# A change to a kernel

A Trainium2 kernel in raw Bass. Each change is traced through the code before it is run; then its result is given, and at the end why.

## The inputs

The reference program's inputs, by name, type and shape:

~~~text
L0_attn_x: float32 [1, 4096, 256]
L0_attn_Wq: float32 [256, 256]
L0_attn_bq: float32 [256]
L0_attn_Wk: float32 [2, 256, 256]
L0_attn_bk: float32 [2, 256]
L0_attn_Wv: float32 [2, 256, 256]
L0_attn_bv: float32 [2, 256]
L0_attn_Wo: float32 [256, 256]
L0_attn_bo: float32 [256]
L0_attn_ln_g: float32 [256]
L0_attn_ln_b: float32 [256]
L0_ffn_gate_w: float32 [256, 8]
L0_ffn_bias: float32 [8]
L0_ffn_up_w: float32 [8, 256, 1024]
L0_ffn_up_b: float32 [8, 1024]
L0_ffn_down_w: float32 [8, 1024, 256]
L0_ffn_down_b: float32 [8, 256]
L0_ffn_sw_up: float32 [256, 1024]
L0_ffn_sb_up: float32 [1024]
L0_ffn_sw_down: float32 [1024, 256]
L0_ffn_sb_down: float32 [256]
L0_c: float32 [1, 256]
L0_wmod: float32 [256, 1536]
~~~

## The kernel

This version passes the check below. Parts that the changes do not touch are left out, as marked.

~~~python
from contextlib import ExitStack
import concourse.bass as bass
from concourse import mybir
ALU = mybir.AluOpType
ACT = mybir.ActivationFunctionType
F32 = mybir.dt.float32
F32R = mybir.dt.float32r
BF16 = mybir.dt.bfloat16
U32 = mybir.dt.uint32
I32 = mybir.dt.int32
AX = mybir.AxisListType
P = 128
N, C = 4096, 256
NT = N // P
TG = 4
NG = NT // TG
CK = C // P
HEADS, D = 16, 16
KV = 2
E, TOPK = 8, 2
INNER = 4 * C
MK = INNER // P
# ... lines 23 to 25 left out
ETL = ET + 1
# ... lines 27 to 32 left out
HALF = 512
# ... lines 34 to 45 left out
def adaln_block(nc, x, Wq, bq, Wk, bk, Wv, bv, Wo, bo, ln_g, ln_b, gate_w, gate_b, up_w, up_b,
                down_w, down_b, sw_up, sb_up, sw_down, sb_down, c, wmod, hs, shd, out):
    f32 = lambda ap: ap.bitcast(F32)
    ctx = ExitStack()
    sem = lambda name: ctx.enter_context(nc.semaphore(name))
    sx = nc.dram_tensor("shared_part", (N, 2 * C), F32, kind="Internal").ap()
    sx_half = sx.rearrange("n (a c) -> (n a) c", c=C)
    x_v = x[0].rearrange("(p t) c -> p t c", t=NT)
    shd_v = sx[:, 0:C].rearrange("(p t) c -> p t c", t=NT)
# ... lines 55 to 87 left out
    sbd_row = keep("sbd_row", [P, C], F32)
# ... lines 89 to 96 left out
    etab = keep("etab", [P, ETL], I32)
# ... lines 98 to 100 left out
    ntab = keep("ntab", [P, ETL], I32)
# ... lines 102 to 106 left out
    sd = att("sd", [P, 2, MK, C], F32R)
# ... lines 108 to 111 left out
    sbu = att("sbu", [P, MK], F32)
# ... lines 113 to 118 left out
    qT = att("qT", [P, CK, NT * P], F32)
# ... lines 120 to 123 left out
    bk_row = p1w("bk_row", [P, KV * C], F32)
# ... lines 125 to 136 left out
    bn0 = p1w("bn0", [P, NT, 6], F32)
    b1 = Map(nc, p1w.at)
    late_at = b1.at
    hT = b1("hT", [P, 2, 2, CK, HALF], F32R)
# ... lines 141 to 151 left out
    ub_raw = b1("ub_raw", [E * MK, P], F32)
    hole = [Map(nc, q_at + (k * NT * P + NT * P // 2) * 4) for k in range(CK)]
# ... lines 154 to 157 left out
    assert hole[0].at <= q_at + NT * P * 4 and hole[1].at <= q_at + 2 * NT * P * 4
    sraw = Map(nc, SRAW)("sraw", [P, 2, CK, INNER], F32)
    sq_a = Map(nc, SRAW)("sq_a", [P, TG, CK, HALF], F32)
    b2 = Map(nc, after_q)
    q5 = b2("q5", [P, CK, HALF], F32)
    sq_c = b2("sq_c", [P, CK, HALF], F32)
# ... lines 164 to 183 left out
    ld_c, ld_ma, ld_mb, ld_b, ld_row, ld_sh, ld_v = [sem(n) for n in (
        "ld_c", "ld_ma", "ld_mb", "ld_b", "ld_row", "ld_sh", "ld_v")]
# ... lines 186 to 188 left out
    (consts, c_silu, c_spread, mod_mm, mod_ok, wt_mm, wa_ok, w_hi1, w_lo1, kb_mm, kb_ok, qb_mm, qb_ok, pool0,
     x_stat, x_mv, rs_ok, v_mm, v_raw, v_eye, v_done, vb_mm, vb_cp, row_mm, row_cp, wo_mm, wo_cp, wo_ga, wo_ln, wo_hi,
     bo_mm, bo_cp, ub_mm, ub_cp, lnb_ok) = [sem(n) for n in (
        "consts", "c_silu", "c_spread", "mod_mm", "mod_ok", "wt_mm", "wa_ok", "w_hi1", "w_lo1", "kb_mm", "kb_ok",
# ... lines 193 to 201 left out
    later = lambda g, n: not isinstance(g, int) or g >= n
# ... lines 203 to 207 left out
    with ExitStack() as mem, nc.Block() as block:
        psG = mem.enter_context(nc.psum_tensor("psG", [P, 4, HALF], F32))
        psR = mem.enter_context(nc.psum_tensor("psR", [P, 2, HALF], F32))
        psT = mem.enter_context(nc.psum_tensor("psT", [P, 2, HALF], F32))
        @block.sync
        def _(sp):
            ctx.enter_context(nc.allow_non_contiguous_dma(reason="short vectors, a channel per partition"))
# ... lines 215 to 218 left out
            sp.dma_start(bk_row[:], bk.rearrange("k c -> (k c)").partition_broadcast(P)).then_inc(ld_b, 16)
            sp.dma_start(bq_col[:], bq.rearrange("(k p) -> p k", p=P)).then_inc(ld_b, 16)
# ... lines 221 to 227 left out
            for dst, src in (
                (bv_row[:], bv.rearrange("k c -> (k c)").partition_broadcast(P)),
                (bo_row[:], bo.partition_broadcast(P)), (sbd_row[:], sb_down.partition_broadcast(P)),
# ... lines 231 to 243 left out
            sp.dma_start(sraw[:, 1].rearrange("p k n -> p (k n)").rearrange("p (k n) -> p k n", k=MK),
                         sw_down.rearrange("(k p) n -> p k n", p=P)).then_inc(ld_sh, 16)
        @block.gpsimd
        def _(pool):
            step = [0]
            def link(ins):
                step[0] += 1
                ins.then_inc(pool0, 1)
# ... lines 252 to 263 left out
            for k in range(CK):
                ins = nc.gpsimd.affine_select(out=eye2[:, k], in_=eye2[:, k], compare_op=ALU.not_equal, fill=1.0,
                                              base=P * k, pattern=[[-1, C]], channel_multiplier=1)
            link(ins)
# ... lines 268 to 285 left out
            link(nc.gpsimd.iota(idt[:], [[1, NT]], base=0, channel_multiplier=NT))
            link(nc.gpsimd.iota(idb[:, :, 0:1], [[1, NT], [0, 1]], base=BIG, channel_multiplier=NT,
                                allow_small_or_imprecise_dtypes=True))
            link(nc.gpsimd.iota(idb[:, :, 1:2], [[2, NT], [0, 1]], base=1, channel_multiplier=2 * NT,
# ... lines 290 to 298 left out
            nc.gpsimd.tensor_scalar(sbd_row[:], sbd_row[:], 0.1, None, ALU.mult)
# ... lines 300 to 319 left out
            nc.gpsimd.tensor_tensor(woA[:], woA[:], gate_a[:].unsqueeze(1).broadcast_to([P, CK, C]), ALU.mult
# ... lines 321 to 327 left out
            def split(n):
# ... lines 329 to 331 left out
                w = (su[:, :, k, at],
                     sd[:, :, k * MK // 2:(k + 1) * MK // 2].rearrange("p b m n -> p b (m n)")[:, :, at])[a]
# ... lines 334 to 345 left out
        def _(act):
# ... lines 347 to 386 left out
            def query(g, o):
                act.wait_ge(q_mm, CK * g + o + 1)
                nc.scalar.activation(qT[:, o, HALF * g:HALF * g + HALF], psR[:, o], ACT.Silu,
# ... lines 390 to 399 left out
            def scale_values():
                for i in range(KV):
                    act.wait_ge(v_eye, i + 1)
                    for k in range(CK):
                        nc.scalar.activation(wv[:, k, i * C:(i + 1) * C], wA[:, 3 + i, k], ACT.Copy,
                                             scale=s_col[:, k:k + 1]).then_inc(v_done, 1)
            def output():
# ... lines 407 to 411 left out
                nc.scalar.copy(ubias[:], psG[:, 2, 0:E * MK]).then_inc(ub_cp, 1)
                act.wait_ge(bo_mm, 1)
                nc.scalar.copy(bo_s[:], psG[:, 3, 0:C]).then_inc(bo_cp, 1)
            def project():
                act.wait_ge(wo_ga, 1)
                for k in range(CK):
                    nc.scalar.activation(woA[:, k], woA[:, k], ACT.Copy, scale=lng_col[:, k:k + 1]).then_inc(wo_ln, 1)
                act.wait_ge(wo_ln, CK)
                nc.scalar.copy(wo[:, 0], woA[:]).then_inc(wo_hi, 1)
            def square(g):
                act.wait_ge(q_silu, CK * g + CK)
                nc.scalar.activation(square_of(g), qT[:, :, HALF * g:HALF * g + HALF], ACT.Square, bias=expo[:, 0, 0:1]
                                     ).then_inc(sq_ok, 1)
            for g in range(NG):
# ... lines 426 to 432 left out
                    values()
                if g + 1 < NG:
                    high(g + 1, 0)
# ... lines 436 to 450 stand in the diff
            act.wait_ge(k_mm, TG * NG)
            nc.scalar.activation(q5[:], qT[:, :, 0:HALF], ACT.Identity, bias=expo[:, 0, 0:1]).then_inc(q_pre, 1)
            square(1)
# ... lines 454 to 460 left out
            nc.scalar.copy(GT[:, 2:4].rearrange("p j k n -> p (j k n)"), psR[:, 1]).then_inc(g_tc, 1)
# ... lines 462 to 464 left out
        def _(pe):
# ... lines 466 to 479 left out
            def turn(g, k):
                pe.wait_ge(xn_ok, TG * g + TG)
                if g:
                    pe.wait_ge(lo1, 2 * g - 1 + k)
                for t in range(TG):
                    mm = nc.tensor.transpose(psT[:, k, t * P:(t + 1) * P], xn[:, g % XR, t, k * P:(k + 1) * P], ident[:])
                mm.then_inc(tp1, 1)
            pe.wait_ge(consts, 1)
# ... lines 488 to 495 stand in the diff
                for k in range(CK):
# ... lines 497 to 502 stand in the diff
                    for k in range(CK):
                        mm = nc.tensor.matmul(psG[:, 0, 8 + o:9 + o], wA[:, 2, k, o * P:(o + 1) * P], sa_col[:, k:k + 1],
                                              start=(k == 0), stop=(k == CK - 1))
                mm.then_inc(qb_mm, 1)
            def keys(g, t):
# ... lines 508 to 511 left out
                if g == 0 and t == 1:
                    pe.wait_ge(kb_ok, 1)
                if t >= 2:
                    pe.wait_ge(k_ev, TG * g + t - 1)
                elif g > LATER:
                    pe.wait_ge(k_ev, TG * (g - 1) + t + 3)
                elif g:
                    pe.wait_ge(q_silu, CK * (g - 1) + t + 1)
                n = 0
                for k in range(CK):
                    for a, b in ((0, 0), (0, 1), (1, 0)):
                        mm = nc.tensor.matmul(psR[:, t % 2], hT[:, g % 2, a, k, t * P:(t + 1) * P],
# ... lines 524 to 526 left out
            def queries(g, o):
# ... lines 528 to 531 left out
                for k in range(CK):
                    for a, b in ((0, 0), (0, 1), (1, 0)):
                        mm = nc.tensor.matmul(psR[:, o], wq[:, b, k, o * P:(o + 1) * P], hT[:, g % 2, a, k],
# ... lines 535 to 543 left out
            def rows():
# ... lines 545 to 548 left out
                for i in range(2):
                    for k in range(CK):
                        mm = nc.tensor.matmul(psG[:, 3 * i], c_rows[:, k], mw_b[:, k, i * HALF:(i + 1) * HALF],
# ... lines 552 to 557 left out
            def output():
# ... lines 559 to 562 left out
                nc.tensor.transpose(psG[:, 2, 0:E * MK], ub_raw[:], ident[0:E * MK, 0:E * MK]).then_inc(ub_mm, 1)
# ... lines 564 to 575 left out
            for g in range(NG - 1):
# ... lines 577 to 589 left out
                turn(g + 1, 0)
                turn(g + 1, 1)
# ... lines 592 to 625 left out
            for j in range(4):
                pe.wait_ge(g_cp, 4)
                for k in range(CK):
                    at = (j % 2) * C + k * P
                    mm = nc.tensor.transpose((psT[:, 0], psR[:, 1])[j // 2][:, at:at + P], Gs[:, j, k * P:(k + 1) * P],
# ... lines 631 to 636 left out
            for j in range(4):
                kv, hf = j // 2, j % 2
                for k in range(CK):
                    at = kv * C + hf * P
                    mm = nc.tensor.matmul(psR[:, 0, j * P:(j + 1) * P], GT[:, j, k], wv[:, k, at:at + P],
# ... lines 642 to 645 left out
        def _(dve):
# ... lines 647 to 667 left out
            nc.vector.tensor_copy(c_rows[:], c_act[:].unsqueeze(2).broadcast_to([P, CK, P])).then_inc(c_spread, 1)
# ... lines 669 to 674 left out
            nc.vector.tensor_copy(sa_rows[:], psG[:, 0, 0:CK].unsqueeze(2).broadcast_to([P, CK, P])).then_inc(mod_ok, 1)
            weight(2)
            rest(0)
            rest(1)
            def low(g, k):
# ... lines 680 to 691 stand in the diff
                if f:
                    dve.wait_ge(g_mm, TG * (f - 1) + t + 1)
                nc.vector.scalar_tensor_tensor(
                    kn[:, t].rearrange("p (h d) -> p h d", d=D),
                    ks[:, t].rearrange("p (h d) -> p h d", d=D), 0.5,
                    kinv[:, t].unsqueeze(2).broadcast_to([P, KV * HEADS, D]), ALU.add, ALU.mult
                ).then_inc(k_n, 1)
            flat = lambda t: t[:].rearrange("p t h -> p (t h)")
            def body(g, more):
                def evac(t):
# ... lines 702 to 704 left out
                    nc.vector.tensor_tensor(kraw[:, t % 2], psR[:, t % 2], bk_row[:], ALU.add).then_inc(k_ev, 1)
# ... lines 706 to 710 left out
                def link(ins):
                    n[0] += 1
                    ins.then_inc(k_inv, 1)
# ... lines 714 to 718 left out
                if not g:
# ... lines 720 to 725 left out
                    nc.vector.tensor_copy(lnb_rows[:], lnb_col[:].unsqueeze(2).broadcast_to([P, CK, P])
# ... lines 727 to 736 left out
                elif more:
# ... lines 738 to 773 left out
            def chain(ins):
                nn[0] += 1
                ins.then_inc(rq_ok, 1)
# ... lines 777 to 790 left out
            for j in range(4):
                kv, hf = j // 2, j % 2
                nc.vector.scalar_tensor_tensor(sts[:, j], bv_row[:, kv * C + hf * P:kv * C + hf * P + P],
                                               Gs[:, j, C:C + 1], psR[:, 0, j * P:(j + 1) * P],
# ... lines 795 to 808 left out
    zT = b2("zT", [P, 2, CK, HALF], F32R)
    z2 = b2("z2", [P, TG, C], F32)
    lgT = z2[0:E, 0:HALF // C].rearrange("e a c -> e (a c)")
    assert b2.at <= late_at, (b2.at, late_at)
    b2 = Map(nc, late_at)
    gf = b2("gf", [P, 2, HALF], F32)
    ghi = b2("ghi", [P, 3, HALF], F32R)
    glo = b2("glo", [P, 3, HALF], F32R)
# ... lines 817 to 820 left out
    h2T = b2("h2T", [P, 2, 2, CK, HALF], F32R)
    sh = b2("sh", [P, TG, C], F32)
# ... lines 823 to 836 left out
    io_k = b2("io_k", [P, E, NT // 2], F32)
# ... lines 838 to 848 left out
    tcmp = gej[:].rearrange("p j e -> p (j e)")[:, 0:E * NT // 2].rearrange("p (e t) -> p e t", e=E)
# ... lines 850 to 856 left out
    raw_dn = raw("raw_dn", [P, MK, C], F32)
# ... lines 858 to 860 left out
    wdn = [m(f"wdn{i}", [P, 2, MK, C], F32R) for i, m in enumerate((slot0, slot1))]
    assert b2.at <= SRAW, (b2.at, SRAW)
    tb_c, tb_d, tb_pool, tab_ok, pad_st, db_in, up_in, dn_in, w_hi, w_ok = [sem(n) for n in (
        "tb_c", "tb_d", "tb_pool", "tab_ok", "pad_st", "db_in", "up_in", "dn_in", "w_hi", "w_ok")]
# ... lines 865 to 871 left out
    assert bx.at <= x_at + NT * C * 4
    h_in = [sem(f"h_in{i}") for i in range(2)]
    m_in = [sem(f"m_in{i}") for i in range(2)]
    def entry(eng, table, j, most):
        return eng.value_load(table[0:1, bass.ds(j, 1)], min_val=0, max_val=most)
# ... lines 877 to 879 left out
        sp.dma_start(meta[:, u], hs[bass.ds(row, TR), C:ROW].rearrange("(h p) c -> p h c", p=P)).then_inc(m_in[u], 16)
    up_v = up_w.rearrange("e (k p) n -> e p k n", p=P)
    down_v = down_w.rearrange("e (k p) n -> e p k n", p=P)
# ... lines 883 to 905 stand in the diff
             "scat", "u_mm", "u_g", "u_hi", "u_lo", "d_mm", "sh_ev", "sh_st", "x_st", "zero_st")
    (o_mm, o_ev, stat2, self2, rse2, rstd2, zo_ok, tz_mm, tz_hi,
     tz_lo, xb_ok, a_mm, x_ev, z2_ok, h2_set, h2_ok, th_mm, th_hi, th_lo, gt_row, gt_cp, gt_mm, gt_ev, gt_sc, rt_dve, rt_oh,
     rt_mm, pos_ok, scat, u_mm, u_g, u_hi, u_lo, d_mm, sh_ev, sh_st, x_st, zero_st) = [sem(n) for n in names]
    def staggered(eng, body):
# ... lines 911 to 913 left out
        with eng.Fori(1, NG // 2 - 1) as i:
            body(2 * i + 1, 1, True, True)
            body(2 * i + 2, 0, True, True)
        body(NG - 1, 1, True, True)
        body(NG, 0, False, True)
    PASSES = ((0, 0), (0, 1), (1, 0))
    with ExitStack() as mem, nc.Block() as block:
        psU = mem.enter_context(nc.psum_tensor("psU", [P, 2, HALF], F32))
        psY = mem.enter_context(nc.psum_tensor("psY", [P, 2, HALF], F32))
        psZ = mem.enter_context(nc.psum_tensor("psZ", [P, 2, HALF], F32))
        psO = mem.enter_context(nc.psum_tensor("psO", [P, HALF], F32))
        psM = mem.enter_context(nc.psum_tensor("psM", [P, HALF], F32))
        GATE, RANK, TOTAL = 64, 96, 128
        @block.tensor
        def _(pe):
            def body(g, q, att_on, ffn_on):
# ... lines 930 to 939 left out
                def queries(n, o):
                    s = 0
                    for k in range(CK):
                        for a, b in PASSES:
                            mm = nc.tensor.matmul((psU, psY)[n - LATER][:, o], wq[:, b, k, o * P:(o + 1) * P],
# ... lines 945 to 947 left out
                def outs(h):
                    if not h:
                        pe.wait_ge(q_pre, g + 1)
                    if later(g, 1) or h:
# ... lines 952 to 958 left out
                def turn_z(k):
                    pe.wait_ge(zo_ok, TG * g + TG)
                    if later(g, 1):
# ... lines 962 to 978 left out
                def turn_h(k):
                    pe.wait_ge(h2_ok, TG * g + TG)
                    pe.wait_ge(tz_lo, 2 * g + 1 + k)
                    for t in range(TG):
                        mm = nc.tensor.transpose(psZ[:, k, t * P:(t + 1) * P], h2[:, q, t, k * P:(k + 1) * P], ident[:])
                    mm.then_inc(th_mm, 1)
                def gate():
                    pe.wait_ge(th_lo, 2 * f + 2)
                    if later(f, 1):
                        pe.wait_ge(u_g, MK * f)
# ... lines 989 to 1005 left out
                def rank():
                    pe.wait_ge(rt_oh, f + 1)
                    nc.tensor.matmul(psM[:, RANK:RANK + TG * E], tri[:], ohb[:].rearrange("p t e -> p (t e)"),
                                     start=True, stop=False, skip_group_check=True)
                    for t in range(TG - 1):
                        n = TG - 1 - t
                        nc.tensor.matmul(psM[:, RANK + (t + 1) * E:RANK + TG * E].rearrange("p (t e) -> p t e", e=E),
                                         one_b[:], ohb[:, t:t + 1].broadcast_to([P, n, E]), start=False,
                                         stop=(t == TG - 2), skip_group_check=True)
                    for t in range(TG):
                        mm = nc.tensor.matmul(psM[:, TOTAL:TOTAL + E], one_b[:], ohb[:, t], start=(t == 0),
                                              stop=(t == TG - 1))
                    mm.then_inc(rt_mm, 1)
                def up(m):
                    if later(f, 1) or m >= 2:
                        pe.wait_ge(u_g, MK * f + m - 1)
                    if m == 0:
                        pe.wait_ge(th_lo, 2 * f + 2)
                    n = 0
                    for k in range(CK):
                        for a, b in PASSES:
                            mm = nc.tensor.matmul(psU[:, m % 2], su[:, b, k, m * P:(m + 1) * P], h2T[:, r, a, k],
                                                  start=(n == 0), stop=(n == 5))
                            n += 1
                    mm.then_inc(u_mm, 1)
                def down(m):
                    pe.wait_ge(u_lo, MK * f + m + 1)
                    if m == 0 and later(f, 1):
                        pe.wait_ge(sh_ev, 2 * f)
                    for t in range(TG):
                        for n, (a, b) in enumerate(PASSES):
                            lhs = (ghi, glo)[a][:, m % 3, t * P:(t + 1) * P]
                            mm = nc.tensor.matmul(psY[:, t // 2, (t % 2) * C:(t % 2 + 1) * C], lhs, sd[:, b, m],
                                                  start=(m == 0 and t % 2 == 0 and n == 0),
                                                  stop=(m == MK - 1 and n == 2), skip_group_check=True)
                    mm.then_inc(d_mm, 1)
                def chunk(m):
                    if ffn_on:
                        if m < MK:
                            up(m)
                        if m >= 2:
                            down(m - 2)
                if att_on:
# ... lines 1049 to 1051 left out
                chunk(0)
                if ffn_on:
                    turn_gate()
# ... lines 1055 to 1072 stand in the diff
                if att_on:
                    turn_z(0)
                    turn_z(1)
                if first:
                    queries(LATER, 1)
                if ffn_on:
                    down(2)
                if att_on:
# ... lines 1081 to 1083 left out
                chunk(5)
                if att_on:
                    attend(1)
                if ffn_on and att_on:
                    rank()
                chunk(6)
                chunk(7)
# ... lines 1091 to 1094 left out
                if att_on:
                    turn_h(0)
                    turn_h(1)
                chunk(8)
                chunk(9)
# ... lines 1100 to 1103 left out
        def _(act):
            def body(g, q, att_on, ffn_on):
# ... lines 1106 to 1109 left out
                def gelu(m):
                    act.wait_ge(u_mm, MK * f + m + 1)
                    if later(f, 1) or m >= 2:
                        act.wait_ge(u_lo, MK * f + m - 1)
                    nc.scalar.activation(gf[:, m % 2], psU[:, m % 2], ACT.Gelu, bias=sbu[:, m:m + 1]).then_inc(u_g, 1)
                    act.wait_ge(u_g, MK * f + m + 1)
                    if later(f, 1) or m >= 3:
                        act.wait_ge(d_mm, MK * f + m - 2)
                    nc.scalar.copy(ghi[:, m % 3], gf[:, m % 2]).then_inc(u_hi, 1)
                def query(n, o):
                    act.wait_ge(q_mm, CK * n + o + 1)
                    nc.scalar.activation(qT[:, o, HALF * n:HALF * n + HALF], (psU, psY)[n - LATER][:, o], ACT.Silu,
                                         bias=bq_col[:, o:o + 1]).then_inc(q_silu, 1)
                def square(n):
                    act.wait_ge(q_silu, CK * n + CK)
                    nc.scalar.activation(square_of(n), qT[:, :, HALF * n:HALF * n + HALF], ACT.Square,
# ... lines 1126 to 1128 left out
                    act.wait_ge(gt_ev, f + 1)
                    nc.scalar.activation(sc[:], lg[:], ACT.Sigmoid).then_inc(gt_sc, 1)
                if not att_on:
# ... lines 1132 to 1138 stand in the diff
                    gelu(1)
                    score()
                    gelu(2)
# ... lines 1142 to 1144 left out
                if att_on:
# ... lines 1146 to 1154 left out
                if att_on and not (isinstance(g, int) and g == NG - 1):
                    g2 = g + 1
                    act.wait_ge(o_mm, 2 * g2)
                    src = qT[:, :, bass.ds(HALF * g2, HALF)]
# ... lines 1159 to 1164 left out
                if att_on:
                    high(th_mm, th_hi, h2T[:, q], 0)
                    high(th_mm, th_hi, h2T[:, q], 1)
# ... lines 1168 to 1175 stand in the diff
                f, r = g - 1, 1 - q
                def tile(t):
                    return X[:, bass.ds(TG * g + t, 1), :].rearrange("p a c -> p (a c)")
# ... lines 1179 to 1186 left out
                def out_read(h):
                    dve.wait_ge(o_mm, 2 * g + h + 1)
                    inv = nq[:, 1, bass.ds(NQ * g + 2 * h * HEADS, 2 * HEADS)].unsqueeze(2).broadcast_to([P, 2 * HEADS, D])
# ... lines 1190 to 1218 left out
                def x_mean():
                    if later(g, 1):
# ... lines 1221 to 1225 left out
                def x_norm():
                    dve.wait_ge(rstd2, 2 * g + 2)
                    if later(g, 2):
# ... lines 1229 to 1238 left out
                def low_g(m):
                    if ffn_on:
                        dve.wait_ge(u_hi, MK * f + m + 1)
# ... lines 1242 to 1245 left out
                def step(ins):
                    n[0] += 1
                    ins.then_inc(rt_dve, 1)
# ... lines 1249 to 1253 left out
                def gate_read():
                    dve.wait_ge(gt_mm, f + 1)
                    nc.vector.tensor_tensor(lg[:], psM[:, GATE:GATE + TG * E].rearrange("p (t e) -> p t e", e=E),
                                            gb_row[:].unsqueeze(1).broadcast_to([P, TG, E]), ALU.add
# ... lines 1258 to 1267 left out
                def choose_two():
                    step(nc.vector.tensor_copy(ixf[:], ix[:, :, 0:TOPK]))
                    for k in range(TOPK):
                        step(nc.vector.tensor_tensor(oh[:, k], iota_e[:].unsqueeze(1).broadcast_to([P, TG, E]),
                                                     ixf[:, :, k:k + 1].broadcast_to([P, TG, E]), ALU.is_equal))
                    nc.vector.tensor_tensor(ohb[:], oh[:, 0], oh[:, 1], ALU.add).then_inc(rt_oh, 1)
                def choose_rest():
# ... lines 1275 to 1277 left out
                    step(nc.vector.scalar_tensor_tensor(wt[:], mx[:, :, 0:TOPK], 0.1,
                                                        dn[:, 1].unsqueeze(2).broadcast_to([P, TG, TOPK]),
# ... lines 1280 to 1282 left out
                    for k in range(TOPK):
                        last = nc.vector.tensor_tensor(wd[:, k], oh[:, k], wt[:, :, k:k + 1].broadcast_to([P, TG, E]),
# ... lines 1285 to 1287 left out
                    nc.vector.tensor_copy(h2[:, r, :, C:C + 1].bitcast(U32), idt[:, bass.ds(TG * f, TG)].unsqueeze(2))
                    nc.vector.tensor_copy(h2[:, r, :, C + E + 1:C + E + 3], idb[:, bass.ds(TG * f, TG)])
                def place():
                    dve.wait_ge(rt_mm, f + 1)
                    step(nc.vector.tensor_tensor(rk[:], psM[:, RANK:RANK + TG * E].rearrange("p (t e) -> p t e", e=E),
                                                 run[:].unsqueeze(1).broadcast_to([P, TG, E]), ALU.add))
                    step(nc.vector.tensor_tensor(rk[:], rk[:], reg_e[:].unsqueeze(1).broadcast_to([P, TG, E]), ALU.add))
# ... lines 1295 to 1304 left out
                def shared_read(f):
                    dve.wait_ge(d_mm, MK * f + MK)
                    if later(f, 1):
                        dve.wait_ge(sh_st, 16 * f)
                    for h in range(2):
                        nc.vector.scalar_tensor_tensor(sh[:, 2 * h:2 * h + 2],
                                                       psY[:, h].rearrange("p (t c) -> p t c", c=C), 0.1,
                                                       sbd_row[:].unsqueeze(1).broadcast_to([P, 2, C]),
                                                       ALU.mult, ALU.add).then_inc(sh_ev, 1)
                if not att_on:
                    gate_copy()
                    shared_read(f - 1)
# ... lines 1317 to 1326 left out
                    low_g(3)
                    table_spans()
                    low_g(4)
# ... lines 1330 to 1341 stand in the diff
                    gate_copy()
                out_stats(0)
                if ffn_on:
                    gate_read()
                    if later(f, 1):
                        shared_read(f - 1)
# ... lines 1348 to 1379 left out
            def chain(ins):
                nn[0] += 1
                ins.then_inc(rq_ok, 1)
                dve.wait_ge(rq_ok, nn[0])
            tn = [0]
            def link(ins):
                tn[0] += 1
                ins.then_inc(tb_d, 1)
                dve.wait_ge(tb_d, tn[0])
            per_tile = lambda a: a.unsqueeze(1).broadcast_to([P, ETL, a.shape[-1]])
            def table_experts():
                dve.wait_ge(tb_c, 1)
                link(nc.vector.tensor_tensor(tcmp, run[:].unsqueeze(2).broadcast_to([P, E, NT // 2]), io_k[:], ALU.is_gt))
                link(nc.vector.tensor_reduce(ntl[:], tcmp, AX.X, ALU.add))
                link(nc.vector.tensor_tensor(tsel[:], upto[:], ntl[:].unsqueeze(1).broadcast_to([P, E, E]), ALU.mult))
                link(nc.vector.tensor_reduce(tend[:], tsel[:], AX.X, ALU.add))
                link(nc.vector.tensor_tensor(gecm[:], io_t[:].unsqueeze(2).broadcast_to([P, ETL, E]), per_tile(tend[:]),
# ... lines 1397 to 1399 left out
                nc.vector.tensor_copy(etab[:], tabf[:, 0]).then_inc(tab_ok, 1)
            def table_used():
                link(nc.vector.tensor_scalar(used[:], run[:], 0.0, None, ALU.is_gt))
                link(nc.vector.tensor_tensor(tbeg[:], tend[:], ntl[:], ALU.subtract))
                link(nc.vector.tensor_tensor(tsel[:], tend[:].unsqueeze(2).broadcast_to([P, E, E]),
                                             tend[:].unsqueeze(1).broadcast_to([P, E, E]), ALU.is_ge))
# ... lines 1406 to 1434 left out
            def table_next():
                link(nc.vector.tensor_tensor(gej[:], io_t[:].unsqueeze(2).broadcast_to([P, ETL, E]), per_tile(tbeg[:]),
# ... lines 1437 to 1442 left out
                nc.vector.tensor_copy(ntab[:], tabf[:, 0]).then_inc(tab_ok, 1)
# ... lines 1444 to 1446 left out
        def _(pool):
            def body(g, q, att_on, ffn_on):
# ... lines 1449 to 1454 left out
                def bias(g):
                    xg = X[:, bass.ds(TG * g, TG), :]
                    pool.dma_start(xg, bo_row[:].unsqueeze(1).broadcast_to([P, TG, C]), accum_op=ALU.add
# ... lines 1458 to 1467 left out
                if att_on:
# ... lines 1469 to 1472 left out
                if att_on and not (isinstance(g, int) and g == NG - 1):
# ... lines 1474 to 1478 left out
            def link(ins):
                n[0] += 1
                ins.then_inc(tb_pool, 1)
# ... lines 1482 to 1484 left out
            link(nc.gpsimd.iota(io_k[:], [[0, E], [TR, NT // 2]], base=0, channel_multiplier=0,
# ... lines 1486 to 1496 left out
        def _(sp):
            sp.wait_ge(tb_c, 1)
            for e in range(E):
                sp.dma_start(hs[e * REG:e * REG + TR, :].rearrange("(h p) c -> p h c", p=P),
                             prow[:].unsqueeze(1).broadcast_to([P, 2, ROW])).then_inc(pad_st, 16)
            for g in range(NG):
                sp.dma_start(zero_v[:, TG * g:TG * g + TG, :], prow[:, 0:C].unsqueeze(1).broadcast_to([P, TG, C])
                             ).then_inc(zero_st, 16)
            for f in range(NG - 1):
                sp.wait_ge(sh_ev, 2 * f + 2)
                sp.dma_start(shd_v[:, bass.ds(TG * f, TG), :], sh[:]).then_inc(sh_st, 16)
# ... lines 1508 to 1510 left out
            sp.dma_start(xr_v[:, TG * (NG - 1):NT, :], X[:, TG * (NG - 1):NT, :]).then_inc(x_st, 16)
            sp.wait_ge(tab_ok, 1)
            weights(sp, entry(sp, etab, 0, E - 1))
# ... lines 1514 to 1517 left out
            load_rows(sp, entry(sp, rtab, 0, E * REG - TR), 0)
            load_rows(sp, entry(sp, rtab, 1, E * REG - TR), 1)
# ... lines 1520 to 1523 left out
    gTh = b3("gTh", [P, 2, MK, TR], F32R)
    gTl = b3("gTl", [P, 2, MK, TR], F32R)
# ... lines 1526 to 1541 left out
    MC = MK // 2
    def tiles(eng, body, last=None):
# ... lines 1544 to 1550 left out
        with ExitStack() as nest:
            for j in range(FULL, ET):
                if last is not None:
                    with unneeded(eng, j):
                        last(j)
                nest.enter_context(needed(eng, j))
                body(j, j % 2, j + 1 < ET, j // 2)
            if last is not None:
                last(ET)
    def needed(eng, j):
        return eng.If_ne(eng.to_reg(entry(eng, stab, j, 2)), 2)
    def unneeded(eng, j):
# ... lines 1563 to 1571 stand in the diff
                row = entry(sp, rtab, j, E * REG - TR)
                if later(j, 2):
                    wait(sp, ht_mm, j - 1)
                load_rows(sp, row, u)
            def ahead(j):
                e = entry(sp, ntab, j, E - 1)
                k = entry(sp, ktab, j, E)
                with sp.If_ne(sp.to_reg(e), 0):
                    wait(sp, w_ok, 2 * k + 2)
                    weights(sp, e)
            def tails(j, u):
                row = entry(sp, rtab, j, E * REG - TR)
                if later(j, 2):
# ... lines 1585 to 1587 left out
            def body(j, u, more, i):
                if isinstance(j, int) and j >= FULL:
                    tails(j, u)
                if more:
                    rows(j + 2, u)
                if not isinstance(j, int) or j + 1 < FULL:
                    tails(j + 1, 1 - u)
# ... lines 1595 to 1600 stand in the diff
        @block.tensor
        def _(pe):
            def turn_h(j, u, i):
                pe.wait_ge(h_in[u], 16 * i + 16)
                if later(j, 1):
                    pe.wait_ge(ht_lo, j)
                for k in range(CK):
                    for h in range(2):
# ... lines 1609 to 1615 stand in the diff
                    if later(j, 1):
                        pe.wait_ge(eu_g, MK * j - MK + m + 1)
                for s in range(2):
                    with pe.If_eq(pe.to_reg(slot), s):
                        pe.wait_ge(w_ok, 2 * k_exp + 1)
                        pe.wait_ge(ht_lo, j + 1)
                        for c in range(MC):
                            free(2 * c + 1)
                            for m in (2 * c, 2 * c + 1):
                                n = 0
                                for k in range(CK):
                                    for a, b in PASSES:
                                        mm = nc.tensor.matmul(psU[:, c, (m % 2) * TR:(m % 2 + 1) * TR],
                                                              wup[s][:, a, k, m * P:(m + 1) * P], eT[:, u, b, k],
# ... lines 1630 to 1635 stand in the diff
                for s in range(2):
                    with pe.If_eq(pe.to_reg(slot), s):
                        if more:
                            turn_h(j + 2, u, i + 1)
# ... lines 1640 to 1645 stand in the diff
                            for m in range(MK):
                                for a, b in PASSES:
                                    mm = nc.tensor.matmul(psE[:, u, h * C:(h + 1) * C],
                                                          (gTh, gTl)[a][:, u, m, h * P:(h + 1) * P], wdn[s][:, b, m],
                                                          start=(n == 0), stop=(n == 3 * MK - 1))
# ... lines 1651 to 1658 stand in the diff
                down(j, u, more, i)
            tiles(pe, body)
        @block.scalar
        def _(act):
            def ahead(j, new, which):
# ... lines 1664 to 1670 stand in the diff
                            split_hi(act, k + 1, s, which)
            def high(j, u):
                act.wait_ge(ht_mm, j + 1)
                nc.scalar.copy(eT[:, u, 0].rearrange("p k n -> p (k n)"), psH[:]).then_inc(ht_hi, 1)
            def chunk(j, u, e, c):
                wait(act, eu_mm, MC * j + c + 1)
                if later(j, 1) or c >= 2:
                    wait(act, eu_lo, MC * j + c - 1)
                for m in range(2):
                    nc.scalar.activation(gu[:, c % 2, m], psU[:, c, m * TR:(m + 1) * TR], ACT.Gelu,
                                         bias=ubias[:, bass.ds(e * MK + 2 * c + m, 1)]).then_inc(eu_g, 1)
                act.wait_ge(eu_g, MK * j + 2 * c + 2)
# ... lines 1683 to 1691 stand in the diff
                wait(act, ey_ev, j + 1)
                if later(j, 2):
                    wait(act, w_st[u], 32 * i)
# ... lines 1695 to 1697 left out
            def last(j):
                part_out(j - 1, 1 - j % 2, (j - 1) // 2, entry(act, etab, j - 1, E - 1))
            def body(j, u, more, i):
                new = entry(act, ntab, j, E - 1)
                if more:
# ... lines 1703 to 1709 stand in the diff
                    with unneeded(act, j + 1):
                        high(j + 2, u)
# ... lines 1712 to 1720 stand in the diff
            def ahead(j, new, which):
                with dve.If_ne(dve.to_reg(new), 0):
                    k = entry(dve, ktab, j, E)
                    slot = entry(dve, stab, j, 2)
                    for s in range(2):
                        with dve.If_eq(dve.to_reg(slot), 1 - s):
                            split_lo(dve, k + 1, s, which)
            def low(j, u):
                dve.wait_ge(ht_hi, j + 1)
                nc.vector.tensor_tensor(eT[:, u, 1].rearrange("p k n -> p (k n)"), psH[:],
                                        f32(eT[:, u, 0].rearrange("p k n -> p (k n)")), ALU.subtract).then_inc(ht_lo, 1)
            def low_g(j, u, c):
                dve.wait_ge(eu_hi, MC * j + c + 1)
                nc.vector.tensor_tensor(gTl[:, u, 2 * c:2 * c + 2], gu[:, c % 2],
                                        f32(gTh[:, u, 2 * c:2 * c + 2]), ALU.subtract).then_inc(eu_lo, 1)
            def targets(j, u, i):
                wait(dve, m_in[u], 16 * i + 16)
                if later(j, 2):
# ... lines 1739 to 1748 left out
            def result(j, u, e):
                wait(dve, ey_mm, j + 1)
                if later(j, 1):
                    wait(dve, y_ok, 2 * j)
                nc.vector.tensor_tensor(yc[:], psE[:, u].rearrange("p (h c) -> p h c", c=C),
                                        dbias[:, bass.ds(e, 1), :].broadcast_to([P, 2, C]), ALU.add).then_inc(ey_ev, 1)
            def total(j, u, landed, e):
                wait(dve, g_in[u], landed)
                if later(j, 1):
# ... lines 1758 to 1761 left out
                if later(j, 1):
# ... lines 1763 to 1778 left out
            def end(j, u, more):
                if more:
                    low_g(j + 1, 1 - u, 0)
                if later(j, 1):
                    largest(j - 1)
                if more:
                    low_g(j + 1, 1 - u, 1)
                if later(j, 1):
                    gated(j - 1, 1 - u)
                if more:
                    low_g(j + 1, 1 - u, 2)
            def start(j, u, i):
                e = entry(dve, etab, j - 1, E - 1)
# ... lines 1792 to 1794 left out
                start(j, j % 2, j // 2)
                end(j, j % 2, False)
            def body(j, u, more, i):
# ... lines 1798 to 1804 stand in the diff
                        low(j + 2, u)
                        low_g(j + 1, 1 - u, MC - 1)
                    with unneeded(dve, j + 1):
                        end(j, u, False)
                        low(j + 2, u)
                else:
                    end(j, u, more)
                    if more:
                        low(j + 2, u)
# ... lines 1814 to 1825 stand in the diff
        @block.gpsimd
        def _(pool):
            def gather(j, u, i):
                wait(pool, m_in[u], 16 * i + 16)
                if later(j, 2):
# ... lines 1831 to 1835 left out
                elif later(j, 1):
# ... lines 1837 to 1841 left out
            def body(j, u, more, i):
# ... lines 1843 to 1851 left out
                elif more:
# ... lines 1853 to 1865 left out
            pool.wait_ge(sh_st, 16 * NG)
            gather(0, 0, 0)
            tiles(pool, body, last)
    ctx.close()
# ... lines 1870 to 1889 left out
~~~

## The check

Each version is built for the chip and then run in the instruction-level simulator with its race detector on. The run must end, and the outputs must be finite and agree with the reference within bounds. A version can fail by a data race, a semaphore race, a deadlock, NaN or inf, wrong values, a read of memory that it has not written, or a refusal by the build. The simulator fills memory that was never written with NaN and refuses most reads of bytes that still belong to an earlier tile.

## Change 1, to the kernel above

~~~diff
--- before.py
+++ after.py
@@ -436,15 +436,15 @@
                     high(g + 1, 1)
                 key(g, 2)
                 key(g, 3)
-                if g == 1:
-                    scale_values()
-                    project()
                 if g < LATER:
                     query(g, 0)
                 if g == 0:
                     output()
                 if g < LATER:
                     query(g, 1)
+                if g == 1:
+                    scale_values()
+                    project()
                 if g + 2 < NG:
                     for t in range(TG):
                         normal(g + 2, t)
@@ -488,8 +488,6 @@
             for i in range(3):
                 pe.wait_ge(ld_w[i], 16)
                 weight(i, 1 + i).then_inc(wt_mm, 1)
-            turn(0, 0)
-            turn(0, 1)
             pe.wait_ge(mod_ok, 3)
             pe.wait_ge(wa_ok, 2)
             for i in range(KV):
@@ -497,6 +495,8 @@
                     mm = nc.tensor.matmul(psR[:, 1, i * C:(i + 1) * C], sa_rows[:, k], wA[:, i, k],
                                           start=(k == 0), stop=(k == CK - 1))
             mm.then_inc(kb_mm, 1)
+            turn(0, 0)
+            turn(0, 1)
             def query_bias():
                 pe.wait_ge(wa_ok, 3)
                 for o in range(CK):
@@ -680,12 +680,12 @@
                 dve.wait_ge(hi1, 2 * g + k + 1)
                 nc.vector.tensor_tensor(hT[:, g % 2, 1, k], psT[:, k], f32(hT[:, g % 2, 0, k]), ALU.subtract
                                         ).then_inc(lo1, 1)
+            dve.wait_ge(ld_b, 32)
+            dve.wait_ge(kb_mm, 1)
+            nc.vector.tensor_tensor(bk_row[:], psR[:, 1], bk_row[:], ALU.add).then_inc(kb_ok, 1)
             low(0, 0)
             low(0, 1)
             statistics(1)
-            dve.wait_ge(ld_b, 32)
-            dve.wait_ge(kb_mm, 1)
-            nc.vector.tensor_tensor(bk_row[:], psR[:, 1], bk_row[:], ALU.add).then_inc(kb_ok, 1)
             rest(2)
             dve.wait_ge(kb_ok, 1)
             def unit(f, t):
@@ -883,23 +883,24 @@
     def weights(sp, e):
         sp.dma_start(raw_up[:], up_v[bass.ds(e, 1)].rearrange("a p k n -> p (a k) n")).then_inc(up_in, 16)
         sp.dma_start(raw_dn[:], down_v[bass.ds(e, 1)].rearrange("a p k n -> p (a k) n")).then_inc(dn_in, 16)
-    def split_hi(act, n, s, which=(0, 1)):
+    def split_hi(act, n, s, which=(0, 1), halves=(0, 1)):
         for i in which:
             wait(act, (up_in, dn_in)[i], 16 * n + 16)
             src = (raw_up, raw_dn)[i][:].rearrange("p k n -> p (k n)")
             dst = (wup, wdn)[i][s][:, 0].rearrange("p k n -> p (k n)")
-            for h in range(2):
+            for h in halves:
                 at = slice(h * W // 2, (h + 1) * W // 2)
                 nc.scalar.copy(dst[:, at], src[:, at]).then_inc(w_hi, 1)
-    def split_lo(dve, n, s, which=(0, 1)):
+    def split_lo(dve, n, s, which=(0, 1), halves=(0, 1)):
         for i in which:
             src = (raw_up, raw_dn)[i][:].rearrange("p k n -> p (k n)")
             hi, lo = [(wup, wdn)[i][s][:, a].rearrange("p k n -> p (k n)") for a in range(2)]
-            for h in range(2):
+            for h in halves:
                 at = slice(h * W // 2, (h + 1) * W // 2)
                 dve.wait_ge(w_hi, 4 * n + 2 * i + h + 1)
                 ins = nc.vector.tensor_tensor(lo[:, at], src[:, at], f32(hi[:, at]), ALU.subtract)
-            ins.then_inc(w_ok, 1)
+            if halves[-1] == 1:
+                ins.then_inc(w_ok, 1)
     names = ("o_mm", "o_ev", "stat2", "self2", "rse2",
              "rstd2", "zo_ok", "tz_mm", "tz_hi", "tz_lo", "xb_ok", "a_mm", "x_ev", "z2_ok", "h2_set", "h2_ok",
              "th_mm", "th_hi", "th_lo", "gt_row", "gt_cp", "gt_mm", "gt_ev", "gt_sc", "rt_dve", "rt_oh", "rt_mm", "pos_ok",
@@ -1055,18 +1056,15 @@
                 if att_on:
                     outs(1)
                 chunk(1)
+                if not att_on:
+                    rank()
                 if first:
                     queries(LATER, 0)
                     norms(3)
                 if isinstance(g, int) and g == 1:
                     pe.wait_ge(gt_ev, 1)
                     norms(7)
-                if att_on:
-                    chunk(2)
-                else:
-                    up(2)
-                    rank()
-                    down(0)
+                chunk(2)
                 chunk(3)
                 if ffn_on:
                     up(4)
@@ -1132,7 +1130,8 @@
                     score()
                     for m in range(MK):
                         gelu(m)
-                    split_hi(act, 0, 0, (0,))
+                        if m in (5, 6):
+                            split_hi(act, 0, 0, (0,), (m - 5,))
                     return
                 if ffn_on:
                     gelu(0)
@@ -1168,8 +1167,6 @@
                 if first:
                     square(NG - 1)
             staggered(act, body)
-            act.wait_ge(sh_ev, 2 * NG)
-            act.dma_start(shd_v[:, TG * (NG - 1):NT, :], sh[:]).then_inc(sh_st, 16)
         @block.vector
         def _(dve):
             def body(g, q, att_on, ffn_on):
@@ -1330,12 +1327,12 @@
                     table_rows()
                     low_g(5)
                     table_used()
+                    split_lo(dve, 0, 0, (0,), (0,))
                     low_g(6)
                     table_slots()
                     low_g(7)
                     table_next()
-                    shared_read(f)
-                    split_lo(dve, 0, 0, (0,))
+                    split_lo(dve, 0, 0, (0,), (1,))
                     return
                 out_read(0)
                 if ffn_on:
@@ -1563,9 +1560,10 @@
         return eng.If_eq(eng.to_reg(entry(eng, stab, j, 2)), 2)
     assert ET % 2 == 1
     with ExitStack() as mem, nc.Block() as block:
+        psH = mem.enter_context(nc.psum_tensor("psH", [P, HALF], F32))
+        mem.enter_context(nc.psum_tensor("ps_free", [P, HALF], F32))
+        psE = mem.enter_context(nc.psum_tensor("psE", [P, 2, HALF], F32))
         psU = mem.enter_context(nc.psum_tensor("psUp", [P, MC, HALF], F32))
-        psH = mem.enter_context(nc.psum_tensor("psH", [P, HALF], F32))
-        psE = mem.enter_context(nc.psum_tensor("psE", [P, 2, HALF], F32))
         @block.sync
         def _(sp):
             def rows(j, u):
@@ -1595,6 +1593,8 @@
                 if more:
                     ahead(j + 1)
             load_tails(sp, entry(sp, rtab, 0, E * REG - TR), 0)
+            sp.wait_ge(sh_ev, 2 * NG)
+            sp.dma_start(shd_v[:, TG * (NG - 1):NT, :], sh[:]).then_inc(sh_st, 16)
             sp.dma_start(dbias[:], down_b.partition_broadcast(P)).then_inc(db_in, 16)
             ahead(0)
             tiles(sp, body)
@@ -1609,7 +1609,7 @@
                         mm = nc.tensor.transpose(psH[:, k * TR + h * P:k * TR + (h + 1) * P],
                                                  hin[:, u, h, k * P:(k + 1) * P], ident[:])
                 mm.then_inc(ht_mm, 1)
-            def up(j, u):
+            def up(j, u, between=None):
                 slot = entry(pe, stab, j, 2)
                 k_exp = entry(pe, ktab, j, E)
                 def free(m):
@@ -1630,6 +1630,8 @@
                                                               start=(n == 0), stop=(n == 5))
                                         n += 1
                             mm.then_inc(eu_mm, 1)
+                            if between is not None and c == 1:
+                                between()
             def down(j, u, more, i):
                 slot = entry(pe, stab, j, 2)
                 k_exp = entry(pe, ktab, j, E)
@@ -1640,6 +1642,8 @@
                         pe.wait_ge(w_ok, 2 * k_exp + 2)
                         if later(j, 2):
                             pe.wait_ge(ey_ev, j - 1)
+                        elif j == 0:
+                            pe.wait_ge(sh_ev, 2 * NG)
                         pe.wait_ge(eu_lo, MC * j + MC)
                         for h in range(2):
                             n = 0
@@ -1651,8 +1655,7 @@
                                     n += 1
                         mm.then_inc(ey_mm, 1)
             turn_h(0, 0, 0)
-            up(0, 0)
-            turn_h(1, 1, 0)
+            up(0, 0, lambda: turn_h(1, 1, 0))
             def body(j, u, more, i):
                 if more:
                     up(j + 1, 1 - u)
@@ -1664,7 +1667,7 @@
                 with act.If_ne(act.to_reg(new), 0):
                     k = entry(act, ktab, j, E)
                     slot = entry(act, stab, j, 2)
-                    if later(j, 1):
+                    if which[0] and later(j, 1):
                         wait(act, ey_mm, j)
                     for s in range(2):
                         with act.If_eq(act.to_reg(slot), 1 - s):
@@ -1683,9 +1686,9 @@
                 if later(j, 2):
                     act.wait_ge(ey_mm, j - 1)
                 nc.scalar.copy(gTh[:, u, 2 * c:2 * c + 2], gu[:, c % 2]).then_inc(eu_hi, 1)
-            def chunks(j, u, e):
+            def chunks(j, u, e, turn=MC - 1):
                 for c in range(MC):
-                    if c == MC - 1:
+                    if c == turn:
                         high(j + 1, 1 - u)
                     chunk(j, u, e, c)
             def part_out(j, u, i, e):
@@ -1703,7 +1706,6 @@
                     e1 = entry(act, etab, j + 1, E - 1)
                 if later(j, 1):
                     part_out(j - 1, 1 - u, i - 1 + u, entry(act, etab, j - 1, E - 1))
-                ahead(j, new, (0,))
                 if more and isinstance(j, int) and j + 1 >= FULL:
                     with needed(act, j + 1):
                         chunks(j + 1, 1 - u, e1)
@@ -1712,9 +1714,12 @@
                 elif more:
                     chunks(j + 1, 1 - u, e1)
                 ahead(j, new, (1,))
+                if more:
+                    ahead(j + 1, entry(act, ntab, j + 1, E - 1), (0,))
             high(0, 0)
             split_hi(act, 0, 0, (1,))
-            chunks(0, 0, entry(act, etab, 0, E - 1))
+            chunks(0, 0, entry(act, etab, 0, E - 1), 2)
+            ahead(0, entry(act, ntab, 0, E - 1), (0,))
             tiles(act, body, last)
         @block.vector
         def _(dve):
@@ -1798,7 +1803,6 @@
                 new = entry(dve, ntab, j, E - 1)
                 if later(j, 1):
                     start(j, u, i)
-                ahead(j, new, (0,))
                 if more and isinstance(j, int) and j + 1 >= FULL:
                     with needed(dve, j + 1):
                         end(j, u, True)
@@ -1814,12 +1818,21 @@
                         low_g(j + 1, 1 - u, MC - 1)
                 targets(j, u, i)
                 ahead(j, new, (1,))
+                if more:
+                    ahead(j + 1, entry(dve, ntab, j + 1, E - 1), (0,))
+            dve.wait_ge(d_mm, MK * NG)
+            dve.wait_ge(sh_st, 16 * (NG - 1))
+            for h in range(2):
+                nc.vector.scalar_tensor_tensor(sh[:, 2 * h:2 * h + 2], psE[:, h].rearrange("p (t c) -> p t c", c=C), 0.1,
+                                               sbd_row[:].unsqueeze(1).broadcast_to([P, 2, C]), ALU.mult, ALU.add
+                                               ).then_inc(sh_ev, 1)
             low(0, 0)
             split_lo(dve, 0, 0, (1,))
             for c in range(MC):
-                if c == MC - 1:
+                if c == 2:
                     low(1, 1)
                 low_g(0, 0, c)
+            ahead(0, entry(dve, ntab, 0, E - 1), (0,))
             dve.wait_ge(db_in, 16)
             dve.wait_ge(io_ok, 1)
             tiles(dve, body, last)
~~~

### Trace

1. Hunks in order.
   - ACT phase 1: `scale_values()` and `project()` move behind both `query` calls (psR, wv, woA; v_done, wo_ln, wo_hi).
   - PE start: `turn(0, 0)` and `turn(0, 1)` move behind the key-bias matmuls (psT, psR bank 1; tp1, kb_mm).
   - DVE: the bk_row add moves ahead of `low(0, *)` (kb_ok, lo1).
   - `split_hi`/`split_lo` take `halves` (w_hi, w_ok).
   - PE phase 2, last group: `rank()` moves before `up(2)` (psM; rt_mm).
   - ACT last group: the wup slot 0 split runs after gelu 5 and gelu 6.
   - ACT: the last shd_v store goes away.
   - DVE last group: split halves move, `shared_read(f)` goes.
   - Phase 3: PSUM order psH, ps_free, psE, psUp.
   - SP: waits for sh_ev, then the store.
   - PE: `between` in `up`; `down(0)` waits for sh_ev.
   - ACT/DVE: `ahead(j, ., (0,))` moves to the end of body j-1; `high(1, 1)`/`low(1, 1)` move to c == 2; DVE drains psE into sh first.

2. ACT phase 1. With g = 1, `query(1, 0)` waits `q_mm` >= 3, and only then does ACT raise `v_done`. Could PE wait for v_done or wo_hi before `queries(1, *)`? The PE loop body is left out, so its order cannot be seen. The printed `keys(g, t)` for g = 2 waits on `q_silu`, which the move makes earlier.

3. PE start. The key-bias matmuls wait `mod_ok` 3 and `wa_ok` 2. DVE prints the last mod_ok increment and `weight(2)` ahead of `low`, and PE issues the three `weight` calls of its `for i in range(3)` loop before this point. Nothing printed there depends on tp1. DVE then waits `kb_mm` 1, adds, and goes to `low(0, 0)`, which needs hi1 and so tp1; PE issues the turns right after kb_mm. No cycle is visible. `keys(0, 1)` still waits `kb_ok` 1 before overwriting psR bank 1.

4. Halves and counts. ACT emits w_hi 1 (up, half 0) after gelu 5 and 2 (up, half 1) after gelu 6; the down split gives 3 and 4. DVE waits `4 * n + 2 * i + h + 1` = 1, 2, 3, 4. `if halves[-1] == 1` raises w_ok only on half 1, so w_ok is 1 after up and 2 after down. The first lo half has no increment of its own, but it is earlier in DVE's FIFO and an increment on the later instruction covers both halves, as it did with both halves in one call.

5. Last group, PE: `up(0)`, `turn_gate()`, `up(1)`, `rank()`, `up(2)`, `down(0)`. With f = 7, `up(1)` waits `u_g` >= 56, an old count. `rank` waits `rt_oh` >= 8. ACT runs `score()` before any gelu, so score needs only gt_ev, which needs turn_gate, already issued. If DVE placed `low_g(2)` before `choose_two()`, the move would hang. Those DVE lines are left out; `low_g(0)` and `low_g(1)` there would be harmless, because up(0) and up(1) precede rank. rank's write to psM follows gate_read through rt_oh.

6. ACT after gelu 5 waits `up_in` 16. SP issues it after `tab_ok` 1 and after sh_ev 14 for f = 6. sh_ev 14 comes from `shared_read(6)` early in this group. tab_ok 1 comes from `table_experts`, which makes the tend and ntl used by `table_used`, so it precedes the new `split_lo`. DVE then waits w_hi 1, which follows gelu 5. gelu 6 needs u_lo 61 (low_g 4) and d_mm 60; gelu 7 needs u_lo 62 (low_g 5), already issued before the split. No cycle.

7. Does writing wup slot 0 after gelu 5 hit something live? Formerly the hi write came after gelu 7, when all `up` matmuls had finished reading su and h2T. Now up(6) and up(7) may still run. The lo write also loses the d_mm wait inside `shared_read`. The base of slot 0 is left out, so the overlap stays undecided. Attention data of group 7 is finished, since up(0) waits `th_lo` 16.

8. PSUM. Phase 2: psU banks 0-1, psY 2-3, psZ 4-5, psO 6, psM 7. Phase 3: psH 0, ps_free 1, psE 2-3, psUp (MC = 4) 4-7; the total is 8. psE therefore names psY's bytes. Under the old order (psUp 0-3) it would not. DVE waits `d_mm` 64 and reads psE[:, h] as 2 x 256, an fp32 PSUM input with sbd_row in SBUF as the other; legal. PE meanwhile writes bank 0 and banks 4-7. The first write to psE is `down(0)`, behind `sh_ev` 16; `down(1)` follows it in PE order.

9. The sh buffer. DVE waits `sh_st` 112 before writing, so the store of group 6 has landed. SP waits sh_ev 16 and stores; sh_st reaches 128, which pool awaits before gather. Could a phase 3 buffer overlie sh? The map of b3 is left out. The removed ACT store had no waiter but pool, so its read of sh could already reach into phase 3, which makes an overlap unlikely rather than excluded. SP's wait cannot cycle: DVE's drain depends only on phase 2 counts.

10. `between`. up(0, 0) emits turn_h(1, 1, 0) in both If arms, one of which runs, after eu_mm 2. It waits `h_in[1]` 16 and `ht_lo` 1, and up(0) already waited for the latter. ACT does `high(1, 1)` before chunk 2 and needs ht_mm 2, available. DVE: low_g 0, 1, low(1, 1), low_g 2. Chunk 2 needs eu_lo 1, chunk 3 needs eu_lo 2. All are met, and psH is overwritten only after both its readers.

11. `ahead` moved. Trip j = 0: the prelude splits expert 1's up half. SP `ahead(0)` waits `w_ok` 2, raised by the down split ahead of it on DVE. w_hi 5, 6 come next, then `ahead(0, (1,))` gives 7, 8, then `ahead(1, (0,))`. Order holds whenever ntab is nonzero, and the set j = 0..ET-1 is unchanged by `if more`.
    The (0,) part drops `wait(act, ey_mm, j)`. The other wup slot was last read by up(j - 1), and ACT has finished `chunks(j)`, which waits `eu_mm` MC*j + 4, so that read is over. wdn keeps its wait: `which[0]` is 1 there.

12. Middle trip: SP's `ahead(j + 1)` waits w_ok 2k + 2, made by an (1,) split of body j or earlier, ahead of the new block on ACT and DVE. PE's turn_h(j + 2) precedes down(j)'s waits, and up(j + 1) needs only gelus of tile j. At an unneeded tile, stab = 2 matches neither `If_eq(slot, 1 - s)`, so the unguarded call does nothing.

13. Weighing. No printed line yields a fault. The riskiest new access is DVE's read of psE as psY, closed by the reordered allocation, `d_mm` 64 and the `sh_ev` wait in `down(0)`. What remains open is the placement of slot 0 and two hidden orders, which would give a race or a hang. The forecast is that the version passes.

Verdict before the run: it passes the check (chance of passing: 77 in 100).

### Result

The version read memory that it had not written, or went out of bounds.

~~~text
RuntimeError: Attempt to read data for psum tensor psE (id: 11) accessed memory that's potentially conflicting with
  - psY (line 923, 
~~~

## Trying a fix

The message, cut after "line 923,", refuses a read through `psE` (id 11); line 923 belongs to `psY`. Phase 2 places `psU` in banks 0-1 and `psY` in 2-3. Change 1 places `psH` in bank 0, `ps_free` in 1 and `psE` in 2-3. Its new DVE loop reads `psE[:, h]` after `d_mm` 64, but `down(0)` of phase 3 writes `psE` only after `sh_ev` 16, which that loop raises. So nothing has been written through `psE`, and the bytes still belong to `psY`. Step 8 matched addresses, not owners. The repair here gives both phases one tensor. Reading the released `psY` would rest on a handle whose allocation has ended, so `psY` is held in `ctx` and phase 3 uses it as `psE`. `psH` and `psUp` are written by PE before their reads.

~~~diff
--- before.py
+++ after.py
@@ -920,6 +920,6 @@
     PASSES = ((0, 0), (0, 1), (1, 0))
     with ExitStack() as mem, nc.Block() as block:
+        psY = ctx.enter_context(nc.psum_tensor("psY", [P, 2, HALF], F32))
         psU = mem.enter_context(nc.psum_tensor("psU", [P, 2, HALF], F32))
-        psY = mem.enter_context(nc.psum_tensor("psY", [P, 2, HALF], F32))
         psZ = mem.enter_context(nc.psum_tensor("psZ", [P, 2, HALF], F32))
         psO = mem.enter_context(nc.psum_tensor("psO", [P, HALF], F32))
@@ -1563,5 +1563,5 @@
         psH = mem.enter_context(nc.psum_tensor("psH", [P, HALF], F32))
         mem.enter_context(nc.psum_tensor("ps_free", [P, HALF], F32))
-        psE = mem.enter_context(nc.psum_tensor("psE", [P, 2, HALF], F32))
+        psE = psY
         psU = mem.enter_context(nc.psum_tensor("psUp", [P, MC, HALF], F32))
         @block.sync
~~~

The drain now reads the tensor that phase 2 wrote, and `down` reuses it behind `sh_ev` 16. `psY` takes banks 0-1, `psU` 2-3; phase 3 adds `psH` 2, `ps_free` 3 and `psUp` 4-7, so the total stays 8. `psY` is allocated before the tensors released ahead of it. Both swapped pairs lie in phase 1's `psG`, whose copies PE awaits through `g_cp` 4. The undecided overlap of weight slot 0 may still hide a second fault. Chance of passing: 77 in 100.

The patched version passed the check.

The run confirms the shared allocation; the patched version was not run on a chip. The patch only quiets the check: apart from the bank numbers, the program makes the same accesses in the same order, and no wait is new. It gives up no part of change 1, though `ps_free` now reserves a bank that the alias no longer needs. The forecast's "whose copies PE awaits through `g_cp` 4" guesses at left-out lines. Allocating `psY` on `ctx` ahead of the `with` should serve equally.

## Why change 1 failed

The deciding rule is stated with the check: most reads, under another name, of bytes that still belong to an earlier tile are refused. Equal addresses do not transfer them. Before the change, `shared_read(f)` read the sums inside phase 2, through the tensor that the matmuls had written.

For this read a chip would likely be unharmed (not run): the Trainium skill's PSUM page describes physical banks whose contents persist, and `dve.wait_ge(d_mm, MK * NG)` orders the read after the final matmul.

The trace in hindsight. Step 8 went wrong. It worked out that psE lies on psY's banks and took that as the proof of safety: "psE therefore names psY's bytes." Its tests were address, operand legality, the `d_mm` 64 wait and the order against PE's later writes. It never asked under which name those bytes had been written.

The printed lines suffice: `psY` is made with `mem.enter_context` in phase 2's `with`, and `psE` is a separate `nc.psum_tensor` in the next one.

Step 13 repeated the mistake: it said that the reordered allocation closed the access, but that order only lines up the addresses. Its "No printed line yields a fault" and its list of what remained open were therefore false too. The bank sums in step 8 recount correctly for the version before the patch; in the patched version `psY` lies in banks 0-1 and `psU` of phase 2 in 2-3. The semaphore counts in steps 4, 6, 9, 10 and 11 recount correctly.

Step 12 is false where it says that up(j+1) "needs only gelus of tile j": the printed `up` also waits for `w_ok` at `2 * k_exp + 1`, which the moved up split raises, and for `ht_lo`, which is j + 2 for that tile. This slip did not cause the failure.

To carry over. When a change carries data across two allocation scopes by making a new tensor land on an old one's bytes, check that the read uses the tensor that was written and that it is still allocated. Matching addresses and a correct semaphore wait do not satisfy this checker.
